# Start-up token sums of super 0 (the third and fourth) moved from the VectorE stream to the GpSimd stream

A Trainium2 kernel in raw Bass, reviewed for correctness before it was run.

## The reference

~~~python
import numpy as np
import jax
import jax.numpy as jnp
def _softmax(x, axis=-1):
    return jax.nn.softmax(x, axis=axis)
def _gelu(x):
    return jax.nn.gelu(x, approximate=True)
def _silu(x):
    return jax.nn.silu(x)
def _sigmoid(x):
    return jax.nn.sigmoid(x)
def _layernorm(x, axis=-1, eps=1e-05):
    m = jnp.mean(x, axis=axis, keepdims=True)
    v = jnp.var(x, axis=axis, keepdims=True)
    return (x - m) / jnp.sqrt(v + eps)
def _scatter_add(tgt, idx, src, axis=0):
    return tgt.at[idx].add(src)
def _segment_sum(src, seg, n):
    return jax.ops.segment_sum(src, seg, n)
kernel_name = 'mk_cond_resid_d2_seqx_r2_223f79'
def setup_inputs(seed: int=0):
    np.random.seed(seed)
    _w = jnp.asarray
    def _rec_inputs():
        import jax
        import jax.numpy as jnp
        _rk = jax.random.key(seed)
        x = -0.0003929 + 0.9999 * jax.random.normal(jax.random.fold_in(_rk, 1), (2, 2048, 512), jnp.float32)
        _lenS = 2048 - jax.random.randint(jax.random.fold_in(_rk, 7), (2,), 0, max(1, 2048 // 4) + 1, jnp.int32)
        _lenS2 = 2048 - jax.random.randint(jax.random.fold_in(_rk, 8), (2,), 0, max(1, 2048 // 4) + 1, jnp.int32)
        itok_B_0_2 = jax.random.randint(jax.random.fold_in(_rk, 11), (2,), 0, 3, jnp.int32)
        itok_B_0_63 = jax.random.randint(jax.random.fold_in(_rk, 12), (2,), 0, 64, jnp.int32)
        return (x, itok_B_0_2, itok_B_0_63)
    x, itok_B_0_2, itok_B_0_63 = _rec_inputs()
    def _L0_cond_setup():
        import jax, jax.numpy as jnp
        import numpy as np
        B, S, D, F, E = (8, 1024, 512, 2048, 5)
        def _dense(x, wi_, wo_):
            return jax.nn.relu(x @ wi_) @ wo_
        key = jax.random.key(seed)
        ks = jax.random.split(key, 9)
        sc = 0.02
        return {'hidden_states': jax.random.normal(ks[0], (B, S, D), jnp.float32), 'type_label': jax.random.randint(ks[1], (B,), 0, E, jnp.int32), 'wi': jax.random.normal(ks[2], (E, D, F), jnp.float32) * sc, 'wo': jax.random.normal(ks[3], (E, F, D), jnp.float32) * sc, 'swi': jax.random.normal(ks[4], (2, D, F), jnp.float32) * sc, 'swo': jax.random.normal(ks[5], (2, F, D), jnp.float32) * sc, 'g1': jax.random.normal(ks[6], (3 * D, D), jnp.float32) * sc, 'g2': jax.random.normal(ks[7], (D, 3), jnp.float32) * sc}
    _L0_cond_all = _L0_cond_setup()
    _L0_cond_in = {k: v for k, v in _L0_cond_all.items() if k in ('wi', 'wo', 'swi', 'swo', 'g1', 'g2')}
    del _L0_cond_all
    def _L1_cond_setup():
        import jax, jax.numpy as jnp
        import numpy as np
        NUM_CATEGORIES = 64
        INPUT_DIM = 512
        HIDDEN_DIM = 512
        B = 128
        S = 64
        key = jax.random.key(seed)
        kx, kc, kw = jax.random.split(key, 3)
        x = jax.random.normal(kx, (B, S, INPUT_DIM), dtype=jnp.float32)
        cat_ids = jax.random.randint(kc, (B,), 0, NUM_CATEGORIES, dtype=jnp.int32)
        W = 0.02 * jax.random.normal(kw, (NUM_CATEGORIES, INPUT_DIM, HIDDEN_DIM), dtype=jnp.float32)
        b = jnp.zeros((NUM_CATEGORIES, HIDDEN_DIM), dtype=jnp.float32)
        return {'x': x, 'cat_ids': cat_ids, 'W': W, 'b': b}
    _L1_cond_all = _L1_cond_setup()
    _L1_cond_in = {k: v for k, v in _L1_cond_all.items() if k in ('W', 'b')}
    del _L1_cond_all
    return {'x': x, 'itok_B_0_2': itok_B_0_2, 'itok_B_0_63': itok_B_0_63, 'L0_cond_wi': _L0_cond_in['wi'], 'L0_cond_wo': _L0_cond_in['wo'], 'L0_cond_swi': _L0_cond_in['swi'], 'L0_cond_swo': _L0_cond_in['swo'], 'L0_cond_g1': _L0_cond_in['g1'], 'L0_cond_g2': _L0_cond_in['g2'], 'L1_cond_W': _L1_cond_in['W'], 'L1_cond_b': _L1_cond_in['b']}
def reference(x, itok_B_0_2, itok_B_0_63, L0_cond_wi, L0_cond_wo, L0_cond_swi, L0_cond_swo, L0_cond_g1, L0_cond_g2, L1_cond_W, L1_cond_b):
    import jax
    import jax.numpy as jnp
    def _L0_cond_ref(hidden_states, type_label, wi, wo, swi, swo, g1, g2):
        import jax, jax.numpy as jnp
        import numpy as np
        B, S, D, F, E = (8, 1024, 512, 2048, 5)
        def _dense(x, wi_, wo_):
            return jax.nn.relu(x @ wi_) @ wo_
        x = hidden_states
        s0 = _dense(x, swi[0], swo[0])
        s1 = _dense(x, swi[1], swo[1])
        wi_sel = wi[type_label]
        wo_sel = wo[type_label]
        h = jax.nn.relu(jnp.einsum('bsd,bdf->bsf', x, wi_sel))
        eo = jnp.einsum('bsf,bfd->bsd', h, wo_sel)
        gate_in = jnp.concatenate([eo[:, 0], s0[:, 0], s1[:, 0]], axis=-1)
        w = jax.nn.softmax(jax.nn.relu(gate_in @ g1) @ g2, axis=-1)
        w = w[:, :, None, None]
        return eo * w[:, 0] + s0 * w[:, 1] + s1 * w[:, 2]
    def _L1_cond_ref(x, cat_ids, W, b):
        import jax, jax.numpy as jnp
        import numpy as np
        NUM_CATEGORIES = 64
        INPUT_DIM = 512
        HIDDEN_DIM = 512
        B = 128
        S = 64
        selected_W = W[cat_ids]
        selected_b = b[cat_ids]
        out = jnp.einsum('bsd,bdh->bsh', x, selected_W) + selected_b[:, None, :]
        return out
    x = x + _L0_cond_ref(x, itok_B_0_2, L0_cond_wi, L0_cond_wo, L0_cond_swi, L0_cond_swo, L0_cond_g1, L0_cond_g2)
    x = x + _L1_cond_ref(x, itok_B_0_63, L1_cond_W, L1_cond_b)
    return x
_drawn_inputs = setup_inputs
def setup_inputs(seed=0):
    import zlib
    import numpy as np
    out = dict(_drawn_inputs(seed))
    spreads = {'L1_cond_b': (0.0, 0.1)}
    factors = {'L0_cond_g1': 8.0, 'L0_cond_g2': 8.0}
    for name, (base, spread) in spreads.items():
        noise = np.random.default_rng([zlib.crc32(name.encode()), seed]).standard_normal(out[name].shape)
        drawn = base * np.exp(spread * noise) if base else spread * noise
        out[name] = jnp.asarray(drawn.astype(out[name].dtype))
    for name, factor in factors.items():
        out[name] = (out[name] * factor).astype(out[name].dtype)
    return out
~~~

## The kernel before

This version passed the check below.

Parts that the change does not touch are left out, as marked.

~~~python
from contextlib import ExitStack
import concourse.bass as bass
from concourse import mybir
F32 = mybir.dt.float32
F32R = mybir.dt.float32r
I32 = mybir.dt.int32
ALU = mybir.AluOpType
ACT = mybir.ActivationFunctionType
AX_X = mybir.AxisListType.X
P = 128
D = 512
KD = D // P
TB = 512
NBATCH, SEQ = 2, 2048
SUPERS = NBATCH * SEQ // (2 * TB)
NETS = 3
GF = 256
HB = 256
STEPS_NET = 4
STEPS_SUPER = NETS * STEPS_NET
STEPS = SUPERS * STEPS_SUPER
HALVES = 2 * STEPS
GATE_PART = [1, 2, 0]
PRODUCTS = 7
UP_BANK = [0, 2, 1, 0, 1, 2, 1]
UP_ANEW = [True, True, False, False, False, False, False]
EARLY = 3
DN_PAIR = [0, 0, 1, 0, 1, 0, 1]
DN_ANEW = [True, False, False, True, False, False, False]
SUM_OF = [None, 0, 1, 3, 3, 1, 2]
SUMS = 4
SUM_LAST = [1, 5, 6, 4]
BEGINS = {1: 1, 2: 2, 3: 3, 6: 4}
ADDS = PRODUCTS - 1
UP_RAW = {0: 0, 3: 1, 5: 3}
DN_RAW = {0: 0, 1: 1, 5: 3}
DN_SUM = {4: 0, 2: 1, 3: 2, 6: 3}
WD_SLOTS = 4
HI_ORDER = [0, 1, 3, 2, 6, 4, 5]
LO_ORDER = [0, 1, 2, 6, 3, 4, 5]
T_COUNT = [(1, 2, 3, 4), (1, 2, 4, 3)]
# ... lines 42 to 53 left out
SETS = (NETS + 1) * STEPS_NET
FIRST_OF_SET = {weight_set(N): N for N in range(STEPS) if prepared(N)}
PREP = [sum(prepared(i) for i in range(N)) for N in range(STEPS + 1)]
PREP_HALF = [sum(prepared_half(i) for i in range(n)) for n in range(HALVES + 1)]
def down_of(N, i):
    return PRODUCTS * N + i
LAST = [0, 1, 3, 2, 5, 4, 6]
LAST_ANEW = [True, False, True, False, False, False, True]
# ... lines 62 to 67 left out
KEPT = [[sum(prepared(e // PRODUCTS) and e % WD_SLOTS == r for e in range(f)) for f in range(PRODUCTS * STEPS + 1)]
        for r in range(WD_SLOTS)]
LOADED = [[sum(not prepared(e // PRODUCTS) and e % WD_SLOTS == r for e in range(f))
# ... lines 71 to 79 left out
BEGUN = [sum(begins(i) for i in range(N)) for N in range(STEPS + 1)]
SPILLS = [sum(spilled(i) for i in range(N)) for N in range(STEPS + 1)]
# ... lines 82 to 86 left out
X_ORDER = [0, 1, 2, 3, 4, 5, 6]
X_ORDER_FIRST = [0, 6, 3, 1, 2, 4, 5]
def x_index(s, i):
    return (X_ORDER if s > 0 else X_ORDER_FIRST).index(i)
PLAIN = [(0, 0, 0, 0), (2, 1, 0, 3), (0, 0, 4, 1), (2, 1, 4, 2), (1, 3, 6, 1), (3, 5, 6, 2), (1, 3, 3, 0), (3, 5, 3, 3)]
PLAIN_WEIGHTS = [(0, 0), (2, 1), (1, 3), (3, 5)]
B12_USED = 3
XADD_BEFORE = {(STEPS - 2, 1): 1, (STEPS - 3, 5): 2, (STEPS - 3, 6): 3, (STEPS - 2, 3): 4}
MIX_SUPERS = SUPERS - 1
SLICES = 4
# ... lines 97 to 106 left out
def build(nc, xT, expert_id, category_id, wi, wo, swi, swo, g1, g2, W, bias, out):
# ... lines 108 to 111 left out
    wu_kept = nc.dram_tensor("wu_kept", [2 * SETS, P, PRODUCTS, 2, HB], F32, kind="Internal").ap()
    wd_kept = nc.dram_tensor("wd_kept", [SETS, PRODUCTS, P, 2, 2, HB], F32, kind="Internal").ap()
    sums_kept = nc.dram_tensor("sums_kept", [SUPERS, NETS, P, SUMS, 2, TB], F32, kind="Internal").ap()
    ctx = ExitStack()
    with ctx:
        def sem(name):
            return ctx.enter_context(nc.semaphore(name))
# ... lines 119 to 128 left out
        KB = 1024
        XH = sb("XH", [P, PRODUCTS, 2 * TB], F32R)
        xl_at = place[0]
        XL = sb("XL", [P, PRODUCTS, 2 * TB], F32R)
        XT = sb("XT", [P, PRODUCTS, 2 * TB], F32, at=xl_at)
        hh_at = place[0]
        HH = sb("HH", [P, PRODUCTS, 2, TB], F32R)
        TOUT = sb("TOUT", [P, 2 * SLICES, D], F32, at=hh_at)
        hl_at = place[0]
        HL = sb("HL", [P, PRODUCTS, 2, TB], F32R)
        HT = sb("HT", [P, PRODUCTS, 2, TB], F32, at=hl_at)
        WS = sb("WS", [P, 4, 2, HB], F32R, at=hh_at + 5 * 4 * KB)
        SR = sb("SR", [P, 4, HB], F32, at=hl_at + 5 * 4 * KB)
        WU = sb("WU", [P, PRODUCTS, 2, HB], F32R)
        WD = sb("WD", [P, WD_SLOTS, 2, 2, HB], F32R)
# ... lines 144 to 146 left out
        ACC = sb("ACC", [P, SUMS, 2, TB])
        r_at = place[0]
        PUR = sb("PUR", [P, 2, 4, HB], F32, at=r_at)
        PUS = sb("PUS", [P, 4, HB], F32, at=r_at + 8 * KB)
        PDR = sb("PDR", [P, 4, 2, HB], F32, at=r_at + 12 * KB)
        PDS = sb("PDS", [P, 4, 2, HB], F32, at=r_at + 20 * KB)
# ... lines 153 to 155 left out
        MB = sb("MB", [P, 2, SUMS, 2 * P], F32, at=r_at + 16 * KB)
        G1c = sb("G1c", [P, KD, D], F32, at=r_at + 16 * KB)
        MX = sb("MX", [P, 2, KD, P], F32, at=r_at + 28 * KB)
        MXL = sb("MXL", [P, 2, KD, P], F32R, at=r_at + 28 * KB)
        MXH = sb("MXH", [P, 2, KD, P], F32R, at=r_at + 32 * KB)
        OUT = sb("OUT", [P, 2, D], F32, at=r_at + 36 * KB)
        XF = sb("XF", [P, SUMS, 2 * TB], F32, at=r_at + 16 * KB)
        XS = sb("XS", [P, 3, 2 * TB], F32, at=r_at + 28 * KB)
# ... lines 164 to 180 left out
        ups_all = ctx.enter_context(nc.psum_tensor("ups", [P, 3, TB], F32))
        ups = [ups_all[:, j, :] for j in range(3)]
        aps = ctx.enter_context(nc.psum_tensor("aps", [P, TB], F32))
        rps = [ctx.enter_context(nc.psum_tensor(f"rps{j}", [P, 2, TB], F32)) for j in range(2)]
# ... lines 185 to 265 left out
        def _(sp):
# ... lines 267 to 271 left out
            def blocks_up(n, experts):
                N = n // 2
# ... lines 274 to 468 left out
                            load_g1(s // 2, 0)
                        if s % 2 == 0 and i == 6 and rel == 8:
                            load_g1(s // 2, 1)
                        if s % 2 == 0 and i == 5 and rel == STEPS_SUPER - 1:
                            load_g1(s // 2, 2)
                        if rel == 10 and i == 2 and s < SUPERS - 1:
                            for j in range(3):
                                load_tokens(s + 1, j)
                        if s % 2 == 1 and rel == 0 and i == 2:
                            load_category(s // 2, cats)
                        if m == STEPS - 4 and i == 1:
                            sp.wait_ge(s_ops, 2 * SLICES * MIX_SUPERS)
                            for k in range(2):
                                sp.dma_start(XF[:, 2 * k:2 * k + 2, :], xT[SUPERS - 1, :, k, :, :]).then_inc(s_xtail, 16)
            for q in range(2 * SLICES):
                sp.wait_ge(s_oev, 2 * SLICES * MIX_SUPERS + q + 1)
                sp.dma_start(out_blk[SUPERS - 1, q % SLICES, :, q // SLICES, :],
                             TOUT[:, q, :]).then_inc(s_out, 16)
            sp.wait_ge(s_out, 16 * (SLICES * MIX_SUPERS + 2 * SLICES))
        def token_sum(eng, s, which):
            last = PRODUCTS * (2 * STEPS_SUPER * s - 1)
            if s > 0:
                eng.wait_ge(s_up, last + (1, 2, 4, 5)[which] + 1)
            if which == 0:
                eng.wait_ge(s_xs[1], 16 * (s + 1))
                eng.wait_ge(s_xs[2], 16 * (s + 1))
                dst, p, q, op = XT[:, 1, :], XS[:, 2, :], XS[:, 1, :], ALU.subtract
            elif which == 1:
                eng.wait_ge(s_xs[0], 16 * (s + 1))
                eng.wait_ge(s_xT, 3 * s + 1)
                dst, p, q, op = XT[:, 2, :] if s > 0 else first_T2, XT[:, 1, :], XS[:, 0, :], ALU.add
            elif which == 2:
                for j in (0, 1):
                    eng.wait_ge(s_xs[j], 16 * (s + 1))
                if s == 0:
                    eng.wait_ge(s_up, B12_USED)
                dst, p, q, op = XT[:, 4, :], XS[:, 1, :], XS[:, 0, :], ALU.subtract
            else:
                eng.wait_ge(s_xs[3], 16 * (s + 1))
                eng.wait_ge(s_xT, 3 * s + 2)
                dst, p, q, op = XT[:, 5, :], XT[:, 3, :], XT[:, 2, :], ALU.subtract
                if s == 0:
                    p, q = first_B21, first_T2
            eng.tensor_tensor(dst, p, q, op).then_inc(s_x4 if which == 3 else s_xT, 1)
        def hidden_sum(eng, N, half, which):
            before = PRODUCTS * (N - 1)
            h11, h12, h22 = (hid[:, q, half, :] for q in range(3))
            if N > 0:
                eng.wait_ge(s_dn, before + (3, 2, 4, 5)[which] + 1)
            elif which == 3:
                eng.wait_ge(s_wsl, 2)
            if which == 0:
                eng.wait_ge(s_relu, 4 * (2 * N + half) + 4)
                dst, p, q, op = HT[:, 3, half, :], h22, h12, ALU.subtract
            elif which == 1:
                eng.wait_ge(s_T[half], 4 * N + T_COUNT[half][0])
                dst, p, q, op = HT[:, 2, half, :], HT[:, 3, half, :], h11, ALU.add
            elif which == 2:
                dst, p, q, op = HT[:, 4, half, :], h12, h11, ALU.subtract
            else:
                eng.wait_ge(s_T[half], 4 * N + T_COUNT[half][1])
                dst, p, q, op = HT[:, 5, half, :], HT[:, 1, half, :], HT[:, 2, half, :], ALU.subtract
            eng.tensor_tensor(dst, p, q, op).then_inc(s_T[half], 1)
        x_from = [(XS, 0, (0, 0), (0, 0)), (XT, 1, (1, 0), (2, 0)), (XT, 2, (2, 0), (0, 1)), (XT, 3, (0, 0), (0, 1)),
                  (XT, 4, (3, 0), (0, 0)), (XT, 5, (0, 1), (0, 0)), (XS, 2, (0, 0), (0, 0))]
        def x_source(s, i):
            if s == 0 and i in (2, 3):
                return first_T2 if i == 2 else first_B21
            return x_from[i][0][:, x_from[i][1], :]
        x_loaded = {0: 0, 3: 3, 6: 2}
        TAIL = [(0, None), (1, None), (3, None), (2, 0), (2, 1)]
        tail_banks = [aps[:, :], ups[2], ups[0], ups[1], rps[1][:, 0, :], rps[1][:, 1, :], rps[0][:, 0, :], rps[0][:, 1, :]]
        def tail_part(t, j, h):
            toks = slice(0, TB) if h is None else slice(2 * P * h, 2 * P * (h + 1))
            return t[:, j, :].rearrange("p (b t) -> p b t", b=2)[:, :, toks]
        @block.gpsimd
        def _(pool):
            def up_sums(n):
                k = 4 * (PREP_HALF[n] - 1)
                A11, A12, A21, A22 = (PUR[:, n % 2, q, :] for q in range(4))
                pool.wait_ge(s_pu[n % 2], 16 * (PREP_HALF[n] // 2 + 1))
                if PREP_HALF[n] > 0:
                    pool.wait_ge(s_wlu, 4 * PREP_HALF[n])
                pool.tensor_tensor(PUS[:, 2, :], A21, A22, ALU.add).then_inc(s_Su, 1)
                pool.tensor_tensor(PUS[:, 0, :], A11, A21, ALU.subtract).then_inc(s_Su, 1)
                pool.wait_ge(s_Su, k + 1)
                pool.tensor_tensor(PUS[:, 1, :], PUS[:, 2, :], A11, ALU.subtract).then_inc(s_Su, 1)
                pool.wait_ge(s_Su, k + 3)
                pool.tensor_tensor(PUS[:, 3, :], A12, PUS[:, 1, :], ALU.subtract).then_inc(s_Su, 1)
            def first_up_sums():
                A11, A12, A21, A22 = (PUR[:, 0, q, :] for q in range(4))
                pool.wait_ge(s_pu[0], 16)
                pool.tensor_tensor(SR[:, 2, :], A21, A22, ALU.add).then_inc(s_S0, 1)
                pool.tensor_tensor(SR[:, 0, :], A11, A21, ALU.subtract).then_inc(s_S0, 1)
                pool.wait_ge(s_S0, 1)
                pool.tensor_tensor(SR[:, 1, :], SR[:, 2, :], A11, ALU.subtract).then_inc(s_S0, 1)
                pool.wait_ge(s_S0, 3)
                pool.tensor_tensor(SR[:, 3, :], A12, SR[:, 1, :], ALU.subtract).then_inc(s_S0, 1)
            def down_sums(N, late):
                k = 4 * PREP[N]
                A11, A12, A21, A22 = (PDR[:, q, :, :] for q in range(4))
                if late:
                    pool.tensor_tensor(PDS[:, 2, :, :], A11, A21, ALU.subtract).then_inc(s_Sd, 1)
                    pool.wait_ge(s_Sd, k + 2)
                    pool.tensor_tensor(PDS[:, 3, :, :], A12, PDS[:, 1, :, :], ALU.subtract).then_inc(s_Sd, 1)
                    return
                pool.wait_ge(s_pd, 16 * (PREP[N] + 1))
                if PREP[N] > 0:
                    pool.wait_ge(s_wld, PRODUCTS * PREP[N])
                pool.tensor_tensor(PDS[:, 0, :, :], A21, A22, ALU.add).then_inc(s_Sd, 1)
                pool.wait_ge(s_Sd, k + 1)
                pool.tensor_tensor(PDS[:, 1, :, :], PDS[:, 0, :, :], A11, ALU.subtract).then_inc(s_Sd, 1)
            def category_identity(b):
                pool.wait_ge(s_wc, 16 * (b + 1))
                for k in range(KD):
                    diag = Wc[:, k, k * P:(k + 1) * P]
                    pool.tensor_tensor(diag, diag, ident[:, :], ALU.add).then_inc(s_wci, 1)
            pool.memset(ones[:, :], 1.0).then_inc(s_ones, 1)
            pool.memset(ident[:, :], 0.0).then_inc(s_idz, 1)
            pool.wait_ge(s_idz, 1)
            pool.affine_select(out=ident[:, :], in_=ident[:, :], compare_op=ALU.not_equal, fill=1.0,
                               base=0, pattern=[[-1, P]], channel_multiplier=1).then_inc(s_ident, 1)
            pool.wait_ge(s_ident, 1)
            up_sums(1)
            first_up_sums()
            up_sums(2)
            hidden_sum(pool, 0, 0, 0)
            hidden_sum(pool, 0, 0, 1)
            down_sums(0, False)
            down_sums(0, True)
            hidden_sum(pool, 0, 0, 2)
            for m in range(STEPS):
                N, d = m + 1, m
                hidden_sum(pool, d, 0, 3)
                if prepared_half(2 * N + 1):
                    up_sums(2 * N + 1)
                if prepared_half(2 * N + 2):
                    up_sums(2 * N + 2)
                if N < STEPS:
                    hidden_sum(pool, N, 0, 0)
                    hidden_sum(pool, N, 0, 1)
                if prepared(N):
                    down_sums(N, False)
                if N < STEPS:
                    hidden_sum(pool, N, 0, 2)
                if prepared(N):
                    down_sums(N, True)
                if m in (STEPS_SUPER, 3 * STEPS_SUPER):
                    category_identity(m // (2 * STEPS_SUPER))
        @block.scalar
        def _(act):
            def token_high(s, i):
                if s > 0:
                    act.wait_ge(s_up, PRODUCTS * (2 * STEPS_SUPER * s - 1) + i + 1)
                _, _, (sums, fourth), _ = x_from[i]
                if sums:
                    act.wait_ge(s_xT, 3 * s + sums)
                elif fourth:
                    act.wait_ge(s_x4, s + 1)
                else:
                    act.wait_ge(s_xs[x_loaded[i]], 16 * (s + 1))
                act.activation(XH[:, i, :], x_source(s, i), ACT.Copy).then_inc(s_xhi, 1)
            def up_high(n, late):
                if n > 0:
                    act.wait_ge(s_up, PRODUCTS * (n - 1) + (PRODUCTS if late else EARLY))
                if PREP_HALF[n] > 0:
                    act.wait_ge(s_wuk[late], 16 * PREP_HALF[n])
                act.wait_ge(s_Su, 4 * (PREP_HALF[n] - 1) + (4 if late else 3))
                if late:
                    act.activation(WU[:, 3:6:2, 0, :], PUR[:, n % 2, 1:4:2, :], ACT.Copy).then_inc(s_whu, 1)
                    act.activation(WU[:, 4:7:2, 0, :], PUS[:, 2:4, :], ACT.Copy).then_inc(s_whu, 1)
                else:
                    act.activation(WU[:, 0, 0, :], PUR[:, n % 2, 0, :], ACT.Copy).then_inc(s_whu, 1)
                    act.activation(WU[:, 1:3, 0, :], PUS[:, 0:2, :], ACT.Copy).then_inc(s_whu, 1)
            def down_high(N, i):
                e = down_of(N, i)
                r = e % WD_SLOTS
                if e >= WD_SLOTS:
                    act.wait_ge(s_dn, e - WD_SLOTS + 1)
                if KEPT[r][e]:
                    act.wait_ge(s_wdk[r], 16 * KEPT[r][e])
                if i in DN_RAW:
                    act.wait_ge(s_pd, 16 * (PREP[N] + 1))
                    src = PDR[:, DN_RAW[i], :, :]
                else:
                    act.wait_ge(s_Sd, 4 * PREP[N] + DN_SUM[i] + 1)
                    src = PDS[:, DN_SUM[i], :, :]
                act.activation(WD[:, r, :, 0, :], src, ACT.Copy).then_inc(s_whd, 1)
            def first_product(n):
                act.wait_ge(s_up, PRODUCTS * n + 1)
                if n > 1:
                    act.wait_ge(s_relu, 4 * n)
                    act.wait_ge(s_ev, 2 * (n - 2) + 1)
                else:
                    act.wait_ge(s_warm, 1)
                act.activation(ups[1][:, :], ups[0][:, :], ACT.Copy).then_inc(s_p1, 1)
            def seventh_product(n):
                act.wait_ge(s_up, PRODUCTS * n + 2)
                if n > 1:
                    act.wait_ge(s_ev, 2 * (n - 2) + 1)
                act.activation(w[:, :], ups[2][:, :], ACT.Copy).then_inc(s_w, 1)
            def chain(n):
                act.wait_ge(s_up, PRODUCTS * n + 3)
                if n > 1:
                    act.wait_ge(s_ev, 2 * (n - 1))
                act.activation(u[:, :], ups[1][:, :], ACT.Copy).then_inc(s_u, 1)
            def relu_11(n):
                N, half = n // 2, n % 2
                act.wait_ge(s_up, PRODUCTS * n + 4)
                if N > 0:
                    act.wait_ge(s_T[half], 4 * (N - 1) + T_COUNT[half][2])
                    act.wait_ge(s_hlo, PRODUCTS * (N - 1) + 1)
                act.activation(hid[:, 0, half, :], ups[0][:, :], ACT.Relu).then_inc(s_relu, 1)
            def relu_22(n):
                act.wait_ge(s_ev, 2 * (n - 1) + 1)
                act.activation(hid[:, 2, n % 2, :], hid[:, 2, n % 2, :], ACT.Relu).then_inc(s_relu, 1)
            def relu_21(n):
                act.wait_ge(s_ev, 2 * n)
                act.activation(HT[:, 1, n % 2, :], HT[:, 1, n % 2, :], ACT.Relu).then_inc(s_relu, 1)
            def relu_12(n):
                N, half = n // 2, n % 2
                act.wait_ge(s_up, PRODUCTS * n + 7)
                if N > 0:
                    act.wait_ge(s_T[half], 4 * (N - 1) + T_COUNT[half][2])
                act.activation(hid[:, 1, half, :], ups[1][:, :], ACT.Relu).then_inc(s_relu, 1)
            def hidden_high(N, i):
                relus = 4 * (2 * N + 1)
                if i in (0, 6):
                    act.wait_ge(s_relu, relus + (1 if i == 0 else 2))
                    if N > 0:
                        act.wait_ge(s_dn, PRODUCTS * (N - 1) + i + 1)
                    src = hid[:, 0 if i == 0 else 2, :, :]
                else:
                    if i == 1:
                        act.wait_ge(s_relu, relus + 3)
                    else:
                        for half in range(2):
                            act.wait_ge(s_T[half], 4 * N + T_COUNT[half][{3: 0, 2: 1, 4: 2, 5: 3}[i]])
                    src = HT[:, i, :, :]
                if N == 0 and i in (5, 6):
                    act.wait_ge(s_wsk, 32)
                act.activation(HH[:, i, :, :], src, ACT.Copy).then_inc(s_hhi, 1)
            def first_down_product(N):
                for j in range(2):
                    if j == 1:
                        act.wait_ge(s_dn, PRODUCTS * N + 1)
                    else:
                        act.wait_ge(s_d0, N + 1)
                        act.wait_ge(s_warm, 1)
                        if N > 0:
                            if begins(N - 1):
# ... lines 720 to 904 left out
        def _(dve):
# ... lines 906 to 949 left out
                else:
                    dve.wait_ge(s_acc, add_count(M, before))
                if N >= STEPS - 3 and XADD_BEFORE.get((N, i)):
                    dve.wait_ge(s_xadd, XADD_BEFORE[N, i])
                if M < N and begins(M) and super_of(N) % 2 == 1:
                    dve.wait_ge(s_scl, SUMS * (super_of(N) // 2) + (0, 1, 3, 2).index(j) + 1)
                unscaled = super_of(N) % 2 == 0 or begins(N)
                if unscaled:
                    dve.tensor_tensor(ACC[:, j, :, :], src[:, :, :], ACC[:, j, :, :], ALU.add).then_inc(s_acc, 1)
                else:
                    g = GATE_PART[net_of(N)]
                    dve.scalar_tensor_tensor(out=ACC[:, j, :, :], in0=src[:, :, :], scalar=gw[:, g:g + 1],
                                             in1=ACC[:, j, :, :], op0=ALU.mult, op1=ALU.add).then_inc(s_acc, 1)
            def add_tokens(j):
                N = STEPS - 3
                dve.wait_ge(s_acc, (add_count(N, 1), add_count(N, 2), add_count(N - 1, 6), add_count(N, 4))[j])
                dve.wait_ge(s_xtail, 32)
                dve.tensor_tensor(ACC[:, j, :, :], ACC[:, j, :, :],
                                  XF[:, j, :].rearrange("p (b t) -> p b t", b=2), ALU.add).then_inc(s_xadd, 1)
            def block_22(n):
                N, half = n // 2, n % 2
                dve.wait_ge(s_up, PRODUCTS * n + 5)
                dve.wait_ge(s_w, n)
                if N > 0:
                    dve.wait_ge(s_T[half], 4 * (N - 1) + T_COUNT[half][0])
                    dve.wait_ge(s_hlo, PRODUCTS * (N - 1) + low_index(N - 1, 6) + 1)
                dve.tensor_tensor(hid[:, 2, half, :], ups[1][:, :], w[:, :], ALU.add).then_inc(s_ev, 1)
            def block_21(n):
                N, half = n // 2, n % 2
                dve.wait_ge(s_up, PRODUCTS * n + 6)
                dve.wait_ge(s_u, n)
                if N > 0:
                    dve.wait_ge(s_dn, PRODUCTS * (N - 1) + 2)
                dve.tensor_tensor(HT[:, 1, half, :], ups[2][:, :], u[:, :], ALU.add).then_inc(s_ev, 1)
            def first_token(b, net):
                t = STEPS_SUPER * 2 * b + STEPS_NET * (net + 1) - 1
                dve.wait_ge(s_acc, add_count(t, 6))
                if net == 0 and b > 0:
                    dve.wait_ge(s_gpart, KD * 3 * b)
                dve.tensor_scalar(yv[:, net, :].rearrange("p (h j) -> p h j", h=2), ACC[:, 0:2, :, 0], 1.0, None,
                                  ALU.mult).then_inc(s_yv, 1)
            def gate_partial(b, net, j):
                k = KD * (3 * b + net)
                dve.wait_ge(s_yv, 3 * b + net + 1)
                dve.wait_ge(s_g1, 16 * (3 * b + net + 1))
                G = G1c if net == 2 else G1
                if k + j > 0:
                    dve.wait_ge(s_gpart, k + j)
                if net == 0 and j == 0:
                    if b > 0:
                        dve.wait_ge(s_gps, 2 * b)
                    dve.tensor_scalar(gacc[:, :], G[:, j, :], yv[:, net, j:j + 1], None,
                                      ALU.mult).then_inc(s_gpart, 1)
                else:
                    dve.scalar_tensor_tensor(out=gacc[:, :], in0=G[:, j, :], scalar=yv[:, net, j:j + 1],
                                             in1=gacc[:, :], op0=ALU.mult, op1=ALU.add).then_inc(s_gpart, 1)
            def gate_terms(b):
                dve.wait_ge(s_g2, 16)
                dve.wait_ge(s_grelu, b + 1)
                for j in range(KD):
                    dve.tensor_scalar(gp[:, j, :], g2s[:, j, :], gt[:, j:j + 1], None, ALU.mult).then_inc(s_gmix, 1)
            def gate_max(b):
                dve.wait_ge(s_gps, 2 * b + 2)
                dve.reduce_max(ginv[:, :], aps[:, 0:NETS], AX_X).then_inc(s_gch, 1)
                dve.wait_ge(s_gch, 2 * b + 1)
                dve.tensor_scalar(nmax[:, :], ginv[:, :], -1.0, None, ALU.mult).then_inc(s_gch, 1)
            def gate_weights(b):
                dve.wait_ge(s_gexp, b + 1)
                dve.reciprocal(ginv[:, :], gsum[:, :]).then_inc(s_gw2, 1)
                dve.wait_ge(s_gw2, b + 1)
                dve.tensor_scalar(gw[:, :], gexp[:, :], ginv[:, 0:1], None, ALU.mult).then_inc(s_gw, 1)
            def mix_add(s, c, net):
                k = mix_loads(s, c) + net
                dve.wait_ge(s_mb[k % 2], 16 * (k // 2 + 1))
                dve.wait_ge(s_gw, s // 2 + 1)
                if net == 0:
                    dve.wait_ge(s_mx, 32 * (SLICES * s + c + 1))
                if k > 0:
                    dve.wait_ge(s_ms, k)
                X = MX[:, :, :, :].rearrange("p k d t -> p (k d t)")
                Y = MB[:, k % 2, :, :].rearrange("p i t -> p (i t)")
                if s % 2 == 0:
                    dve.scalar_tensor_tensor(out=X, in0=Y, scalar=gw[:, GATE_PART[net]:GATE_PART[net] + 1], in1=X,
                                             op0=ALU.mult, op1=ALU.add).then_inc(s_ms, 1)
                else:
                    dve.tensor_tensor(X, Y, X, ALU.add).then_inc(s_ms, 1)
            def mix_low(s, c):
                dve.wait_ge(s_mh, SLICES * s + c + 1)
                dve.tensor_tensor(MXL[:, :, :, :], MX[:, :, :, :], MXH[:, :, :, :].bitcast(F32),
                                  ALU.subtract).then_inc(s_ml, 1)
            def finish_out(s, c, k):
                dve.wait_ge(s_ops, 2 * (SLICES * s + c) + k + 1)
                dve.wait_ge(s_bias, 16 * (s // 2 + 1))
                if k == 0 and SLICES * s + c > 0:
                    dve.wait_ge(s_out, 16 * (SLICES * s + c))
                dve.tensor_tensor(OUT[:, k, :], aps[:, :], bias_bc[:, :], ALU.add).then_inc(s_oev, 1)
            def category_low(b):
                dve.wait_ge(s_wch, b + 1)
                dve.tensor_tensor(WcL[:, :, :], Wc[:, :, :], WcH[:, :, :].bitcast(F32),
                                  ALU.subtract).then_inc(s_wcl, 1)
            def first_up_low(k):
                src, dst = PLAIN_WEIGHTS[k]
                dve.wait_ge(s_whu, k + 1)
                dve.tensor_tensor(WU[:, dst, 1, :], PUR[:, 0, src, :], WU[:, dst, 0, :].bitcast(F32),
                                  ALU.subtract).then_inc(s_wlu, 1)
            def first_B12_low():
                dve.wait_ge(s_b12h, 1)
                dve.tensor_tensor(XL[:, 4, :], XS[:, 1, :], XH[:, 4, :].bitcast(F32), ALU.subtract).then_inc(s_b12l, 1)
            def first_sums_low(late):
                part = slice(2 * late, 2 * late + 2)
                dve.wait_ge(s_wsh, late + 1)
                dve.tensor_tensor(WS[:, part, 1, :], SR[:, part, :], WS[:, part, 0, :].bitcast(F32),
                                  ALU.subtract).then_inc(s_wsl, 1)
            token_low(0, 0)
            for k in range(4):
                first_up_low(k)
            first_B12_low()
            token_low(0, 6)
            token_low(0, 3)
            token_sum(dve, 0, 0)
            token_sum(dve, 0, 1)
            token_low(0, 1)
            up_low(1, 0)
            token_low(0, 2)
            up_low(1, 1)
            token_sum(dve, 0, 2)
            token_sum(dve, 0, 3)
            token_low(0, 4)
            token_low(0, 5)
            up_low(2, 0)
            block_22(1)
            hidden_low(0, 0)
            block_21(1)
            first_sums_low(0)
            first_sums_low(1)
            down_low(0, 0)
            down_low(0, 1)
            up_low(2, 1)
            for m in range(STEPS - 1):
                N, d = m + 1, m
                a, b = 2 * N, 2 * N + 1
                rel = m % STEPS_SUPER
                s = super_of(m)
                end = m >= 0 and rel == STEPS_SUPER - 2 and s < SUPERS - 1
                start = m > 0 and rel == STEPS_SUPER - 1 and s < SUPERS - 1
                gating = m >= STEPS_SUPER and m % (2 * STEPS_SUPER) == STEPS_SUPER
                mixing = [mix_stages(m, half) for half in range(2)]
                def second(i):
                    step, which = place_of(m, i)
                    if step >= 0:
                        add_sum(step, which)
                    if 0 < i < 5:
                        made(m, i)
                    if gating and i in (1, 2):
                        gate_partial(s // 2, 2, 2 * i - 2)
                        gate_partial(s // 2, 2, 2 * i - 1)
                    if m == STEPS - 3 and i >= 3:
                        add_tokens(i - 3)
                    if m >= 0 and s % 2 == 0 and rel in (8, 9) and 1 <= i <= KD:
                        gate_partial(s // 2, rel - 8, i - 1)
                def made(m, i):
                    for e in made_after(*place_of(m, i)):
                        down_low(e // PRODUCTS, e % PRODUCTS)
                def mix(half, net):
                    for ms, c, stage in mixing[half]:
                        if stage == 0 and net < mix_nets(ms):
                            mix_add(ms, c, net)
                def out_part(half, k):
                    for ms, c, stage in mixing[half]:
                        if stage == 2:
                            finish_out(ms, c, k)
                if d >= 0:
                    hidden_sum(dve, d, 1, 0)
                    hidden_sum(dve, d, 1, 1)
                    hidden_sum(dve, d, 1, 3)
                if m > 0 and prepared_half(a):
                    up_low(a, 1)
                made(m - 1, PRODUCTS - 1)
                hidden_low(d, 1)
                second(0)
                if start:
                    token_low(s + 1, 5)
                if d >= 0:
                    hidden_sum(dve, d, 1, 2)
                    hidden_low(d, 2)
                made(m, 0)
                if d > 0 and slice_of(d) == 0 and super_of(d - 1) % 2 == 0:
                    first_token(super_of(d - 1) // 2, net_of(d - 1))
                if d >= 0:
                    hidden_low(d, 6)
                if start:
                    token_low(s + 1, 6)
                if prepared_half(b):
                    up_low(b, 0)
                block_22(a)
                out_part(0, 0)
                if d >= 0:
                    hidden_low(d, 3)
                second(1)
                if d >= 0:
                    hidden_low(d, 4)
                second(2)
                block_21(a)
                mix(0, 0)
                if d >= 0:
                    hidden_low(d, 5)
                if prepared_half(b):
                    up_low(b, 1)
                mix(0, 1)
                for ms, c, stage in mixing[0]:
                    if stage == 1:
                        mix_low(ms, c)
                second(3)
                out_part(0, 1)
                mix(0, 2)
                if end:
                    token_low(s + 1, 0)
                if gating:
                    gate_terms(s // 2)
                mix(1, 0)
                if prepared_half(b + 1):
                    up_low(b + 1, 0)
                if end:
                    token_sum(dve, s + 1, 0)
                    token_sum(dve, s + 1, 1)
                second(4)
                out_part(1, 0)
                for ms, c, stage in mixing[1]:
                    if stage == 1:
                        mix_low(ms, c)
                if end:
                    token_low(s + 1, 1)
                block_22(b)
                if end:
                    token_sum(dve, s + 1, 2)
                hidden_low(N, 0)
                mix(1, 1)
                second(5)
                if gating:
                    gate_max(s // 2)
                block_21(b)
                if end:
                    token_sum(dve, s + 1, 3)
                    token_low(s + 1, 2)
                out_part(1, 1)
                if not end:
                    made(m, 5)
                second(6)
                if end:
                    token_low(s + 1, 3)
                    made(m, 5)
                    token_low(s + 1, 4)
# ... lines 1202 to 1253 left out
        def _(pe):
# ... lines 1255 to 1260 left out
            def up(n, i):
                N = n // 2
# ... lines 1263 to 1401 left out
_INS = ["x", "itok_B_0_2", "itok_B_0_63", "L0_cond_wi", "L0_cond_wo", "L0_cond_swi", "L0_cond_swo",
        "L0_cond_g1", "L0_cond_g2", "L1_cond_W", "L1_cond_b"]
def kernel(**inputs):
# ... lines 1405 to 1419 left out
    for name in _INS:
        a = _np.ascontiguousarray(laid_out[name])
        arrays[f"in_{name}_dram"] = a
        args.append(nc.dram_tensor(f"in_{name}_dram", a.shape, _mybir.dt.from_np(a.dtype), kind="ExternalInput").ap())
    out = nc.dram_tensor("out_dram", inputs["x"].shape, _mybir.dt.float32, kind="ExternalOutput").ap()
# ... lines 1425 to 1428 left out
~~~

## The change

The start-up stretch loads VectorE heavily with low parts, weight lows and token sums, while GpSimd has only a few weight sums to form. The change issues `token_sum(…, 0, 2)` and `token_sum(…, 0, 3)` on GpSimd, right after `first_up_sums()`. VectorE can then go directly from `up_low(1, 1)` to `token_low(0, 4)`. `token_sum` already takes its engine as an argument and carries its own waits, so the arithmetic and the buffers stay the same.

~~~diff
--- before.py
+++ after.py
@@ -590,8 +590,10 @@
                                base=0, pattern=[[-1, P]], channel_multiplier=1).then_inc(s_ident, 1)
             pool.wait_ge(s_ident, 1)
             up_sums(1)
             first_up_sums()
+            token_sum(pool, 0, 2)
+            token_sum(pool, 0, 3)
             up_sums(2)
             hidden_sum(pool, 0, 0, 0)
             hidden_sum(pool, 0, 0, 1)
             down_sums(0, False)
@@ -1071,10 +1073,8 @@
             token_low(0, 1)
             up_low(1, 0)
             token_low(0, 2)
             up_low(1, 1)
-            token_sum(dve, 0, 2)
-            token_sum(dve, 0, 3)
             token_low(0, 4)
             token_low(0, 5)
             up_low(2, 0)
             block_22(1)
~~~

## The check

The check is the build for the chip, then a run in the instruction-level simulator with its race detector on. The run must end, and the outputs must be finite and agree with the reference within bounds. The ways it can end:

A. it passes
B. a data race: two accesses to the same memory (SBUF, PSUM or DRAM) that nothing orders, a PSUM bank conflict among them
C. a semaphore race: a wait that different increments can meet, or an increment or clear that is not ordered with a wait and can change what the wait sees
D. deadlock or hang: instructions wait on each other for ever, whether the build finds the cycle, the simulator stops, or the run times out
E. NaN or inf turns up in an output or on the way
F. wrong values: finite, but they differ from the reference by more than the check allows
G. a read of memory that was never written or still holds another tile's data, or an access out of bounds
H. the build refuses the kernel: no space, an operand or instruction that the hardware rules do not allow, or a check of the builder such as low-precision accumulation
I. the chip stops the program with an error

## The review, before the run

**The moved code for s = 0.** `which == 2` waits for `s_xs[0]` and `s_xs[1]` at 16 and for `s_up >= B12_USED` (3). It writes `XT[:, 4, :]` and increments `s_xT`. `which == 3` waits for `s_xs[3]` and for `s_xT >= 2`. It writes `XT[:, 5, :] = first_B21 - first_T2` and increments `s_x4`.

**`s_xT`, the place that deserves the least trust.** Before the change all three increments per super came from VectorE in program order: sum 0 made it 1, sum 1 made it 2, sum 2 made it 3. Every waiter shown relies on that numbering:
- `token_sum(dve, 0, 1)` waits for 1, meaning `XT[:, 1, :]` is written.
- `token_high` waits for `3 * s + sums`, with sums 1, 2 and 3 for products 1, 2 and 4.
- `token_sum` with `which == 3` waits for 2, meaning `first_T2` is written.

After the change VectorE makes two of these increments and GpSimd makes the third. Something must therefore place the GpSimd increment after both VectorE ones.

**Does `s_up >= 3` give that order?** `PLAIN` starts with two products on X slot 0 and two on slot 4, using weight slots 0 and 1. `up_high(1, 0)` refills slots 0 to 2 after `EARLY` = 3, so a count of 3 means that those four products are done. They need `token_low(0, 0)`, weight lows and `first_B12_low()`. On VectorE, `token_low(0, 6)`, `token_low(0, 3)`, `token_sum(dve, 0, 0)` and `token_sum(dve, 0, 1)` all come after that. PE can reach 3 before either VectorE sum has run.

**Do the earlier GpSimd waits give it?** `up_sums(1)` waits for `s_pu[1]` and for weight lows through `s_wlu`. With `PREP_HALF[1]` = 1 this is 4, which the four `first_up_low` calls supply. `first_up_sums()` waits for `s_pu[0]` and `s_S0`. None of these follows a token sum.

**Consequences in numbers.**
- If GpSimd finishes first, `s_xT` is 1 with only `XT[:, 4, :]` written. ScalarE's wait for 1 can then pass before `XT[:, 1, :]` exists, and so can the wait in `token_sum(dve, 0, 1)`.
- If sum 0 and the GpSimd sum are done, `s_xT` is 2. The GpSimd wait for 2 is met in part by its own increment, and `which == 3` may read `first_T2` before VectorE writes it.

**Timing.** After the four weight lows GpSimd has eight 256-column sums. VectorE has five 1024-column operations up to the end of sum 1, each a little over 1 µs. The two are of similar length, so timing gives no margin. Even in a lucky run, different increments can meet the waits. The Trainium skill's architecture page says that engines run separate instruction streams ordered only by semaphores.

**`s_x4`.** GpSimd makes the first increment and VectorE the later ones. The later sums wait for a `s_up` count of a much later step, which depends on the first sums. Safe.

**`XT[:, 4, :]` over `XL[:, 4, :]`.** The old B12 low part is read by PE, and `s_up >= 3` covers that read and the VectorE write before it. Safe.

**Readers of slots 4 and 5.** ScalarE waits for `s_xT` 3 or `s_x4` 1. A count of 3 does need all three sums. `token_low` is not shown. It subtracts the high part, so it should follow ScalarE through `s_xhi`, and the order then carries over from GpSimd. Probably safe.

**Deadlock.** GpSimd now blocks on `s_up >= 3` before `up_sums(2)`. The first four products use raw weights and need nothing later from GpSimd. The two VectorE sums do not need GpSimd's increment. No cycle is visible.

**Operands and numerics.** Every operand is SBUF fp32 and the operation is unchanged, so GpSimd's lack of PSUM access does not matter. The later reuse of the places of `first_T2` and `first_B21` is not shown. A writer that waits on the last low part, `token_low(0, 5)`, stays ordered.

**Which fault comes first.** The write of the third sum is itself ordered. Its increment of `s_xT` is the first unordered event, and the possible early read of `first_T2` comes after it. A semaphore report is therefore likelier than a data race.

A 0.05, B 0.12, C 0.76, D 0.02, E 0.01, F 0.02, G 0.01, H 0.01, I 0.00

Forecast: C

## The result

The version failed with a semaphore race.

~~~text
SemaphoreRace: Pool (I-3249) increments semaphore 108:token_sums_T3_T2_T1 from 2 to 3 and is not ordered after DVE (I-8452)'s wait for it >= 1, which can be met by DVE (I-8449) (incremented it to 1) and also by this update: on hardware the wait may pass after either.
~~~

## The repair

A later version passed the same check. Against the failing version:

~~~diff
--- before.py
+++ after.py
@@ -496,18 +496,19 @@
             elif which == 1:
                 eng.wait_ge(s_xs[0], 16 * (s + 1))
                 eng.wait_ge(s_xT, 3 * s + 1)
                 dst, p, q, op = XT[:, 2, :] if s > 0 else first_T2, XT[:, 1, :], XS[:, 0, :], ALU.add
             elif which == 2:
                 for j in (0, 1):
                     eng.wait_ge(s_xs[j], 16 * (s + 1))
                 if s == 0:
                     eng.wait_ge(s_up, B12_USED)
+                    eng.wait_ge(s_xT, 2)
                 dst, p, q, op = XT[:, 4, :], XS[:, 1, :], XS[:, 0, :], ALU.subtract
             else:
                 eng.wait_ge(s_xs[3], 16 * (s + 1))
                 eng.wait_ge(s_xT, 3 * s + 2)
                 dst, p, q, op = XT[:, 5, :], XT[:, 3, :], XT[:, 2, :], ALU.subtract
                 if s == 0:
                     p, q = first_B21, first_T2
             eng.tensor_tensor(dst, p, q, op).then_inc(s_x4 if which == 3 else s_xT, 1)
         def hidden_sum(eng, N, half, which):
~~~

## Why

**The fault.** The two moved calls, `token_sum(pool, 0, 2)` and `token_sum(pool, 0, 3)`, split the increments of one counter between two engines. For s = 0, sums 0, 1 and 2 each add 1 to `s_xT`, and sum 3 adds to `s_x4`. While VectorE issued all of them, 1 meant sum 0 done, 2 meant sum 1 done and 3 meant sum 2 done. The waits are written for that numbering: `eng.wait_ge(s_xT, 3 * s + 1)` in sum 1, `eng.wait_ge(s_xT, 3 * s + 2)` in sum 3, and `act.wait_ge(s_xT, 3 * s + sums)` in `token_high`.

After the move, GpSimd makes the third increment. Its sum 2 waits only for `s_xs[0]`, `s_xs[1]` and `eng.wait_ge(s_up, B12_USED)`, with `B12_USED` = 3. In the printed code none of these comes after VectorE's sum 0 or sum 1; the PE code that raises `s_up` is left out, but the tool's message agrees. Nothing shown earlier in the GpSimd stream does either: `up_sums(1)` and `first_up_sums()` wait for weight loads, weight lows and their own sums.

**The message.** The semaphore's definition is left out, but its name, `token_sums_T3_T2_T1`, fits `s_xT`, since T4 has `s_x4`. The DVE instruction that "incremented it to 1" is sum 0. The only wait for 1 on `s_xT` by VectorE in the printed lines is the one in `token_sum(dve, 0, 1)`, where 3 * 0 + 1 = 1.

In the simulated run the Pool increment took the count from 2 to 3, so it came last and that wait had been met properly. The checker objects because nothing forces this. Had Pool come first, its increment would have made the count 1 and let sum 1 pass before sum 0 had finished.

**The repair.** It adds one line, `eng.wait_ge(s_xT, 2)`, under `if s == 0` in the `which == 2` branch. Before GpSimd's increment only VectorE can raise the count, so 2 now proves that both VectorE sums are done. VectorE's second increment follows its own wait for 1, so GpSimd's increment is ordered after that wait. The order is then sum 0, sum 1, sum 2.

ScalarE's waits for 1, 2 and 3 regain their meanings. GpSimd's later wait for 2 in sum 3 can no longer be met with the help of its own increment, so its read of `first_T2` is ordered after VectorE's write.

This cures the fault and does not merely silence the check, because each count again stands for a fixed set of finished sums. The limit to s == 0 is sufficient in the printed code: the calls for later supers are all `token_sum(dve, s + 1, …)`. The diff has no unrelated line. The move to GpSimd stays.

**What is not settled.** The evidence does not show how often the bad order would occur, or what the new wait costs GpSimd in time. A separate semaphore for sum 2 would be another way, but it would also need changes to ScalarE's waits and the later supers; not run.

## On a chip

Yes, it could do harm: if GpSimd's increment came early, ScalarE could copy `XT[:, 1, :]` or GpSimd could read `first_T2` before it was written, giving wrong values. VectorE's sum 1 could also read `XT[:, 1, :]` while sum 0 was still landing, since the Trainium skill's VectorE page says the drain between two Vector instructions does not make a read after a write safe. This rests on the code and that page; no chip run is shown, and in the simulated run GpSimd came last.

## The review in hindsight

The forecast was C and the result is C. The deciding step was to ask whether `s_up >= 3` places GpSimd's increment after VectorE's two. The review set the VectorE order against `PLAIN` and concluded that "PE can reach 3 before either VectorE sum has run". It then checked the other GpSimd waits and found none that follows a token sum.

It also listed the wait for 1 in `token_sum(dve, 0, 1)`, the wait the tool's message fits. It told the semaphore report apart from the later possible data race on `first_T2`, which is why it chose C over B.

Its timing estimate, that the two engines' work is of similar length, is neither confirmed nor refuted by the run beyond GpSimd having come third. The review rightly did not let the verdict depend on it.

## What to carry to other kernels

When a call moves to another engine, list every increment of each semaphore it touches. If waits give a meaning to each count, all increments up to that count must come in a fixed order, and moving one to a second engine removes the program order that supplied it. Look for a wait on the moved instruction, or earlier in the stream of its new engine, that proves the earlier increments are done; if there is none, one cure is to add one, such as a wait for the preceding count. Check too that only the earlier increments can reach that count, and that every later increment, on any engine, is ordered after the moved one. A run in which the increments happen to arrive in the right order proves nothing about this.
